# A change to a kernel

A Trainium2 kernel in raw Bass. Each change is traced through the code before it is run; then its result is given, and at the end why.

## The inputs

The reference program's inputs, by name, type and shape:

~~~text
x: float32 [128, 64, 128]
ctx_1024: float32 [128, 64, 128]
mask_BxS2_if1: int32 [128, 64]
mask_Bx1xSxS2_ik1: int32 [128, 1, 64, 64]
g_xattn: float32 [2]
g_ffn: float32 [2]
L0_xattn_Wq: float32 [128, 128]
L0_xattn_bq: float32 [128]
L0_xattn_Wk: float32 [128, 128]
L0_xattn_bk: float32 [128]
L0_xattn_Wv: float32 [128, 128]
L0_xattn_bv: float32 [128]
L0_xattn_Wo: float32 [128, 128]
L0_xattn_bo: float32 [128]
L0_ffn_gate_w: float32 [64, 128]
L0_ffn_gate_bias: float32 [64]
L0_ffn_eg_w: float32 [64, 64, 128]
L0_ffn_eu_w: float32 [64, 64, 128]
L0_ffn_ed_w: float32 [64, 128, 64]
L0_ffn_sg_w: float32 [128, 128]
L0_ffn_su_w: float32 [128, 128]
L0_ffn_sd_w: float32 [128, 128]
L1_xattn_Wq: float32 [128, 128]
L1_xattn_Wk: float32 [128, 128]
L1_xattn_Wv: float32 [128, 128]
L1_xattn_Wo: float32 [128, 128]
L1_xattn_bo: float32 [128]
L1_ffn_gate_w: float32 [8, 128]
L1_ffn_gate_up_proj: float32 [8, 1024, 128]
L1_ffn_down_proj: float32 [8, 128, 512]
~~~

## The kernel

This version passes the check below. Parts that the changes do not touch are left out, as marked.

~~~python
from contextlib import ExitStack
import numpy as np
import concourse.bass as bass
from concourse import mybir
F32 = mybir.dt.float32
F32R = mybir.dt.float32r
BF16 = mybir.dt.bfloat16
I32 = mybir.dt.int32
ACT = mybir.ActivationFunctionType
ALU = mybir.AluOpType
AX = mybir.AxisListType
P = 128
# ... lines 13 to 18 stand in the diff
EPS = 1e-5
MASKED = -1e30
# ... lines 21 to 32 left out
ROUTED = 8
# ... lines 34 to 36 left out
QUAD = 4
# ... lines 38 to 41 left out
QUARTER = ROUTED_PAIRS // QUARTERS
# ... lines 43 to 50 left out
def need(eng, sem, value, before=0):
    if isinstance(value, int) and value <= 0:
        return
    eng.wait_ge(sem, value + before)
class Step:
    def __init__(self, i, off, count, per=2):
        self.i, self.off, self.count, self.per = i, off, count, per
    def n(self, k=0):
        return self.i * self.per + (self.off + k)
    def times(self, m, k=0, plus=0):
        return self.i * (self.per * m) + (m * (self.off + k) + plus)
# ... lines 62 to 65 left out
    def parity(self, k=0):
        return (self.off + k) % 2
    def of_parity(self, m, k=0):
        return self.i * m + m * ((self.off + k) // 2 + 1)
    def has(self, k=0):
        return not isinstance(self.i, int) or 0 <= self.n(k) < self.count
# ... lines 72 to 81 left out
        step(Step(0, j, QUADS, 4))
def build(nc, A, rotary, out):
# ... lines 84 to 90 stand in the diff
        def sb(name, shape, dt=F32):
            return stack.enter_context(nc.sbuf_tensor(name, shape, dt))
        def sem(name):
            return stack.enter_context(nc.semaphore(name))
        x_res = sb("x_res", [P, PAIRS, H])
# ... lines 96 to 99 left out
        ident = sb("ident", [P, P])
        head_mask = sb("head_mask", [P, HEADS])
        half_mask = sb("half_mask", [P, HP])
        spread = sb("spread", [P, 2, S], BF16)
        future = sb("future", [P, 2, S])
        cos_sin = sb("cos_sin", [P, 2, 2, S])
        gates = sb("gates", [P, 4])
        tanh_g = sb("tanh_g", [P, 4])
# ... lines 108 to 114 stand in the diff
        tick = sb("tick", [1, 1])
        bias_rot = sb("bias_rot", [P, 2, 2, S])
        bias_v = sb("bias_v", [P, H])
        bias_o = sb("bias_o", [P, H])
        both_hi = sb("both_hi", [P, 2, CHUNKS, P], F32R)
        both_lo = sb("both_lo", [P, 2, CHUNKS, P], F32R)
        gate_hi, up_hi = both_hi[:, 0], both_hi[:, 1]
# ... lines 122 to 128 stand in the diff
        router = sb("router", [P, E1])
        descend = sb("descend", [P, E1])
        number = sb("number", [P, ROW_BLOCKS])
        spare_row = sb("spare_row", [P, BLOCKS], I32)
        earlier = sb("earlier", [P, P], BF16)
# ... lines 134 to 144 left out
        def area(*shape, parts=P):
            size = int(np.prod(shape))
            view = arena[0:parts, spot[0]:spot[0] + size]
            spot[0] += size
            if len(shape) == 2:
                view = view.rearrange("p (a b) -> p a b", a=shape[0])
            elif len(shape) == 3:
                view = view.rearrange("p (a b c) -> p a b c", a=shape[0], b=shape[1])
# ... lines 153 to 175 stand in the diff
        masked = [sb(f"masked{i}", [P, 2, S], BF16) for i in range(2)]
# ... lines 177 to 257 left out
        ps_s = stack.enter_context(nc.psum_tensor("ps_s", [P, 1024], F32))
        ps_t = stack.enter_context(nc.psum_tensor("ps_t", [P, 1024], F32))
        ps = [stack.enter_context(nc.psum_tensor(f"ps_{n}", [P, 512], F32)) for n in "abcd"]
        ps_a, ps_b, ps_c, ps_d = ps
# ... lines 262 to 272 left out
        consts = sem("consts_built")
        const_dma = sem("constants_loaded")
        x_in = [sem(f"x_loaded{c}") for c in range(4)]
        bias_link = sem("bias_rotated")
# ... lines 277 to 286 stand in the diff
                     "sentinels", "stats_done",
                     "x_norm", "x_turned", "x_hi", "x_lo", "logits", "squashed", "rt", "weights_turned", "weight_t",
                     "w_stored", "wide0", "wide1", "wide2",
                     "gate_up", "silu", "gated", "hidden", "down", "y_kept", "y_turned", "x_new",
                     "chosen", "ranked", "placed", "tables", "turned_tables", "rows_filled", "rows", "sent", "weights",
# ... lines 292 to 303 stand in the diff
                        "hidden", "h_turned", "h_t", "y", "y_kept", "y_out0", "y_out1", "y_in0", "y_in1", "mixed",
# ... lines 305 to 307 left out
        rows_dram = nc.dram_tensor("expert_rows", [BLOCKS * P, H + 1], F32).ap()
        sent_dram = nc.dram_tensor("routed_rows", [ROW_BLOCKS * P, H], F32).ap()
        back_dram = nc.dram_tensor("routed_results", [ROW_BLOCKS * P, H], F32).ap()
        y_dram = nc.dram_tensor("expert_results", [TOP1 * TOKENS + BLOCKS * P, H], F32).ap()
        block = stack.enter_context(nc.Block())
# ... lines 313 to 319 stand in the diff
            if L == 1:
                experts_done(eng)
            for j, n in enumerate(("Wq", "Wk", "Wv", "Wo")):
                eng.dma_start(w_nat[:, j, :], W[n]).then_inc(s["small_in"], 16)
            bo = A[f"L{L}_xattn_bo"]
            eng.dma_start(bias_o[:], bo.partition_broadcast(P)).then_inc(s["small_in"], 16)
            if L == 0:
                eng.dma_start(bias_v[:], A["L0_xattn_bv"].partition_broadcast(P)).then_inc(s["small_in"], 16)
# ... lines 328 to 333 left out
        def attn_stream(eng, L, s):
            had = BEFORE[L]
            if L == 0:
                eng.wait_ge(consts, CONSTS)
            fill = sent_dram.rearrange("(n p) d -> p n d", p=P)
            per_pair = ROW_BLOCKS // PAIRS
            def step(p):
                if not p.has():
                    return
# ... lines 343 to 361 stand in the diff
            if L == 0:
                for kind, w, shared in (("gate", "eg_w", "sg_w"), ("up", "eu_w", "su_w"), ("down", "ed_w", "sd_w")):
                    full, sh = A[f"L0_ffn_{w}"], A[f"L0_ffn_{shared}"]
                    for j in range(8):
                        if kind == "down":
                            src = full[8 * j:8 * j + 8].rearrange("e h i -> h e i")
                        else:
                            src = full[8 * j:8 * j + 8].rearrange("(c e) i h -> (e i) c h", e=2)
                        jobs.append((src, 4, kind, 4 * j))
                    jobs.append((sh, 1, kind, 32))
            else:
                gup, dp = A["L1_ffn_gate_up_proj"], A["L1_ffn_down_proj"]
                for kind in ("gate", "up", "down"):
                    for e in range(8):
                        if kind == "down":
                            src = dp[e]
                        else:
                            at = 512 * (kind == "up")
                            src = gup[e, at:at + 512, :].rearrange("(c p) h -> p c h", p=P)
# ... lines 381 to 387 left out
        def moe_loads(eng, L, m):
# ... lines 389 to 395 left out
            for j, (src, n, kind, c) in enumerate(stage_jobs(L)):
                need(eng, m["w_turned"], j + 2 - STAGES if j >= STAGES else 0)
                buf, _ = stage_of(L, j)
                dst = stage[buf][:, 0:n, :]
                if kind == "down" and L == 0 and n == 4:
                    dst = dst.rearrange("p c (e i) -> p (c e) i", e=2)
# ... lines 402 to 495 left out
        def attn_pool(eng, L, s):
            had = BEFORE[L]
            g = nc.gpsimd
# ... lines 499 to 512 stand in the diff
                    need(eng, s["x_mid"], p.n(-1), had["x_mid"])
                    need(eng, s["k_blocks"], p.times(2, 2) if p.has(1) else 2 * PAIRS, had["k_blocks"])
                    row = x_res[:, bass.ds(p.n(-2), 1), :].squeeze(1)
                    g.tensor_tensor(row, row, bias_o[:], ALU.add).then_inc(s["x_new"], 1)
                if p.has(2):
                    par = p.parity()
                    if L == 0:
# ... lines 520 to 540 stand in the diff
        def dense_pool(eng, m):
            g = nc.gpsimd
            eng.wait_ge(sa[0]["x_new"], PAIRS)
            eng.wait_ge(sa[0]["heads_t"], PAIRS)
# ... lines 545 to 549 left out
            eng.wait_ge(m["rows_filled"], 16 * PAIRS)
# ... lines 551 to 600 left out
        def _(pool):
            g = nc.gpsimd
            g.memset(ident[:], 0.0).then_inc(consts, 1)
            g.memset(head_mask[:], 1.0).then_inc(consts, 1)
            g.memset(spread[:], 0.0).then_inc(consts, 1)
# ... lines 606 to 612 stand in the diff
            count_up = arena[:, 0:ROW_BLOCKS].bitcast(I32)
            g.iota(count_up, [[1, ROW_BLOCKS]], channel_multiplier=0).then_inc(consts, 1)
# ... lines 615 to 621 stand in the diff
            g.affine_select(out=earlier[:], in_=earlier[:], compare_op=ALU.is_ge, fill=0.0, base=-1,
                            pattern=[[1, P]], channel_multiplier=-1).then_inc(consts, 1)
            g.affine_select(out=ident[:], in_=ident[:], compare_op=ALU.not_equal, fill=1.0, base=0,
                            pattern=[[-1, P]], channel_multiplier=1).then_inc(consts, 1)
            g.affine_select(out=head_mask[:], in_=head_mask[:], compare_op=ALU.is_ge, fill=0.0, base=0,
                            pattern=[[-HD, HEADS]], channel_multiplier=1).then_inc(consts, 1)
            g.affine_select(out=spread[:], in_=spread[:], compare_op=ALU.not_equal, fill=MASKED, base=0,
                            pattern=[[0, 2], [-1, S]], channel_multiplier=1).then_inc(consts, 1)
            g.affine_select(out=upper[:], in_=upper[:], compare_op=ALU.is_ge, fill=0.0, base=-INTER0,
# ... lines 631 to 642 stand in the diff
            attn_pool(pool, 0, sa[0])
# ... lines 644 to 647 left out
        def attn_pe_setup(eng, L, s):
            had = BEFORE[L]
            t = nc.tensor
            if L == 0:
                eng.wait_ge(consts, CONSTS)
            else:
                experts_done(eng)
            eng.wait_ge(s["small_in"], had["small_in"] + SMALL[L])
# ... lines 656 to 717 stand in the diff
                    need(eng, s[f"ctx{q}"], p.of_parity(16, 3), had[f"ctx{q}"])
                    need(eng, s["heads_out"], p.times(2, -1), had["heads_out"])
# ... lines 720 to 732 stand in the diff
                    need(eng, s["v_blocks"], p.times(2), had["v_blocks"])
                    if p.has(3):
# ... lines 735 to 743 stand in the diff
            t = nc.tensor
            E = EXPERTS[L]
            eng.wait_ge(m["router_in"], 32 if L == 0 else 16)
            t.transpose(misc_ps[:, 0:E], gw_nat[0:E, :], ident[0:E, 0:E]).then_inc(m["w_turned"], 1)
# ... lines 748 to 1041 left out
        def attn_act(eng, L, s):
            had = BEFORE[L]
            a = nc.scalar
# ... lines 1045 to 1074 stand in the diff
            a = nc.scalar
            E = EXPERTS[L]
            eng.wait_ge(m["w_turned"], 1)
            if L == 0:
                a.copy(router_hi[:, 0:E], misc_ps[:, 0:E]).then_inc(m["w_hi"], 1)
            else:
                a.copy(router[:], misc_ps[:, 0:E]).then_inc(m["w_hi"], 1)
            for j, (_, n, kind, c) in enumerate(stage_jobs(L)):
                eng.wait_ge(m["w_turned"], j + 2)
                dst = {"gate": gate_hi, "up": up_hi, "down": down}[kind]
                ins = a.copy(dst[:, c:c + n, :].rearrange("p c h -> p (c h)"), setup_ps[j % 4][:, 0:P * n])
# ... lines 1086 to 1198 left out
        def layer_norm_scales(eng, s, k):
# ... lines 1200 to 1214 left out
            v.reciprocal(rstd[:], ln_tmp[:, 0, :]).then_inc(norm_link, 1)
            eng.wait_ge(norm_link, 7 * k + 7)
        def attn_dve_setup(eng, L, s):
            had = BEFORE[L]
            v = nc.vector
            eng.wait_ge(s["small_in"], had["small_in"] + SMALL[L])
            if L == 0:
# ... lines 1222 to 1230 stand in the diff
                    src = ps_a[:, P * j:P * j + P].rearrange("p (h j r) -> p h r j", h=HEADS, r=2)
                    for half in range(2):
                        for ab in range(2):
                            dst = wqk[:, 2 * ab + j, :].rearrange("p (h r j) -> p h r j", h=HEADS, r=2)
                            v.tensor_copy(dst[:, :, half, :], src[:, :, (half + ab) % 2, :])
                rows = bias_row.rearrange("p q (h j r) -> p q h r j", h=HEADS, r=2)
                for ab in range(2):
                    for half in range(2):
                        dst = bias_perm[:, ab].rearrange("p q (h r j) -> p q h r j", h=HEADS, r=2)
                        for q in range(2):
                            ins = v.tensor_copy(dst[:, q, :, half, :], rows[:, q, :, (half + ab) % 2, :])
                        ins.then_inc(s["bias_turned"], 1)
            else:
                v.tensor_copy(wqk[:, 0:2, :].rearrange("p a b -> p (a b)"), ps_a[:, 0:2 * P])
# ... lines 1245 to 1269 stand in the diff
            v = nc.vector
            if L == 0:
                E = EXPERTS[0]
                eng.wait_ge(consts, CONSTS)
# ... lines 1274 to 1277 left out
        def split_weights(eng, L, m):
            v = nc.vector
            n_lo = 0
            for j, (_, n, kind, c) in enumerate(stage_jobs(L)):
# ... lines 1282 to 1286 left out
                v.tensor_tensor(lo[:, c:c + n, :].rearrange("p c h -> p (c h)"), setup_ps[j % 4][:, 0:P * n],
                                hi[:, c:c + n, :].bitcast(F32).rearrange("p c h -> p (c h)"), ALU.subtract)\
                 .then_inc(m["w_lo"], 1)
        def attn_dve(eng, L, s):
# ... lines 1291 to 1299 stand in the diff
                     .then_inc(s["row_max"], 1)
                if p.has(4):
                    need(eng, s["turned_in"], p.n(3), had["turned_in"])
                    v.tensor_scalar(x_norm[par], x_res[:, bass.ds(p.n(4), 1), :].squeeze(1),
                                    mean[:, bass.ds(p.n(4), 1)], rstd[:, bass.ds(p.n(4), 1)],
                                    ALU.subtract, ALU.mult).then_inc(s["x_norm"], 1)
# ... lines 1306 to 1315 stand in the diff
                    row = x_res[:, bass.ds(p.n(-2), 1), :].squeeze(1)
                    v.tensor_tensor(row, ps_d[:, P:2 * P], row, ALU.add).then_inc(s["x_mid"], 1)
                if p.has(-3):
                    need(eng, s["x_new"], p.n(-2), had["x_new"])
                    v.bn_stats(stats[:, bass.ds(p.n(-3), 1), :].squeeze(1),
# ... lines 1321 to 1377 stand in the diff
            C, E, K = CHUNKS, EXPERTS[0], TOP0
# ... lines 1379 to 1522 left out
                    v.tensor_tensor(row_of[:, pairs, :], in_block, quad_row, ALU.bitwise_or).then_inc(m["rows"], 1)
# ... lines 1524 to 1810 left out
                v.tensor_copy(slot_now[par][0][:, 0:1], slots[:, bass.ds(pair, 1), par]).then_inc(m["rows"], 1)
# ... lines 1812 to 1893 left out
~~~

## The check

Each version is built for the chip and then run in the instruction-level simulator with its race detector on. The run must end, and the outputs must be finite and agree with the reference within bounds. A version can fail by a data race, a semaphore race, a deadlock, NaN or inf, wrong values, a read of memory that it has not written, or a refusal by the build. The simulator fills memory that was never written with NaN and refuses most reads of bytes that still belong to an earlier tile.

## Change 1, to the kernel above

~~~diff
--- before.py
+++ after.py
@@ -13,6 +13,7 @@
 B, S, H = 128, 64, 128
 HEADS, HD = 16, 8
 HP = HEADS // 2
+V_COLS = 2 * 2 * HD + 2
 PAIRS = B * S // P
 TILES = B * S // 512
 NT = 4
@@ -84,7 +85,7 @@
     x_dram = A["x"].rearrange("b s d -> (b s) d").rearrange("(n p) d -> p n d", p=P)
     o_dram = out.rearrange("b s d -> (b s) d").rearrange("(n p) d -> p n d", p=P)
     ctx_dram = A["ctx_1024"].rearrange("b s d -> (b s) d")
-    keep0_dram = A["mask_BxS2_if1"]
+    keep0_dram = A["mask_BxS2_if1"].rearrange("b s -> (b s)")
     keep1_dram = A["mask_Bx1xSxS2_ik1"].rearrange("b u q k -> (b u q) k")
     stack = ExitStack()
     with stack:
@@ -108,7 +109,7 @@
         gw_nat = sb("gw_nat", [64, H])
         wqk = sb("wqk", [P, 4, H])
         wv = sb("wv", [P, H])
-        wo = sb("wo", [P, 2, 2, H])
+        wo = sb("wo", [P, H])
         bias_col = sb("bias_col", [P, 4])
         one = sb("one", [1, 1])
         upper = sb("upper", [P, 1])
@@ -122,7 +123,6 @@
         gate_lo, up_lo = both_lo[:, 0], both_lo[:, 1]
         down = sb("down", [P, CHUNKS, P])
         w_nat = down[:, 0:4, :]
-        wo_nat = down[:, 4:6, :].rearrange("p h (c g d) -> p h c g d", c=2, g=HP)
         bias_row = down[0:1, 6:8, :]
         bias_perm = down[0:1, 8:12, :].rearrange("p (a q) h -> p a q h", a=2)
         stage = [sb(f"stage{i}", [P, 4, P]) for i in range(3)]
@@ -153,23 +153,23 @@
             elif len(shape) == 4:
                 view = view.rearrange("p (a b c d) -> p a b c d", a=shape[0], b=shape[1], c=shape[2])
             return view
-        q_halves = [area(2, 2, S) for _ in range(2)]
+        qk_rot = [area(2, P) for _ in range(2)]
         k_blocks = [area(2, HP, S) for _ in range(2)]
-        scores = [area(HP, 2, S) for _ in range(2)]
+        scores = [area(HEADS, S) for _ in range(2)]
         probs_t = area(HP, P)
         x_norm = [area(H) for _ in range(2)]
         ctx_in = [area(H) for _ in range(2)]
         xc_t = [area(2, P) for _ in range(2)]
-        k_rot = [area(P) for _ in range(2)]
-        v_blocks = [area(HP, 2, 2 * HD + 1) for _ in range(2)]
+        v_blocks = [area(HP, V_COLS) for _ in range(2)]
         rot_terms = area(2, 2, P)
         rot_sum = area(2, P)
         row_max = [area(HEADS) for _ in range(2)]
         row_rsum = area(HEADS)
-        heads_out = [area(2, HP, HD) for _ in range(2)]
+        heads_out = [area(H) for _ in range(2)]
         heads_t = area(P)
-        keep_in = [area(S).bitcast(I32) for _ in range(2)]
-        stage += [scores[i][:, 4 * h:4 * h + 4].rearrange("p g b k -> p g (b k)") for i in range(2) for h in range(2)]
+        keep_in = [area(2 * S).bitcast(I32).rearrange("p (b k) -> p b k", b=2) for _ in range(2)]
+        stage += [scores[i][:, HP * h:HP * h + HP].rearrange("p (c j) k -> p c (j k)", j=2)
+                  for i in range(2) for h in range(2)]
         stage.append(probs_t[:, 0:4])
         STAGES = len(stage)
         assert spot[0] <= 10480, spot
@@ -277,10 +277,10 @@
         out_done = sem("out_stored")
         staged = [sem(f"weights_staged{i}") for i in range(STAGES)]
         tanh_done = sem("tanh_of_gates")
-        names_attn = ["small_in", "w_turned", "wo_arranged", "bias_turned", "attn_ready",
+        names_attn = ["small_in", "w_turned", "bias_turned", "bias_v_kept", "attn_ready",
                       "stats_done", "cleared",
                       "x_norm", "ctx0", "ctx1", "keep0", "keep1", "turned_in", "xc_t", "projected", "v_projected", "rot_terms",
-                      "rot_sum", "q_halves", "k_rot", "k_blocks", "v_blocks", "masked", "qk", "row_max", "shifted", "exp",
+                      "rot_sum", "qk_rot", "k_blocks", "v_blocks", "masked", "qk", "row_max", "shifted", "exp",
                       "p_turned", "probs_t", "pv", "rsum", "heads_out", "heads_turned", "heads_t", "y", "x_mid",
                       "x_new"]
         names_moe = ["w_turned", "w_hi", "w_lo", "w_down", "router_in",
@@ -292,12 +292,13 @@
                      "q_in0", "q_in1", "q_in2", "q_in3", "q_turned", "q_hi", "q_lo", "q_both", "q_silu", "q_hidden",
                      "q_hidden_turned", "q_hidden_t", "q_y", "q_y_kept", "q_out0", "q_out1", "q_out2", "q_out3",
                      "back0", "back1", "back2", "back3", "back4", "mixed"]
+        CLEARED = 6
         sa = [{n: sem(f"a_{n}") for n in names_attn}]
         sa.append(dict(sa[0], stats_done=sem("a1_stats_done")))
         BEFORE = [dict.fromkeys(names_attn, 0), dict.fromkeys(names_attn, PAIRS)]
-        BEFORE[1].update(small_in=160, w_turned=3, wo_arranged=2, attn_ready=1, cleared=10, q_halves=2 * PAIRS,
-                         k_blocks=2 * PAIRS, v_blocks=2 * PAIRS, masked=2 * PAIRS, heads_out=2 * PAIRS,
-                         ctx0=8 * PAIRS, ctx1=8 * PAIRS, keep0=16 * PAIRS, keep1=16 * PAIRS)
+        BEFORE[1].update(small_in=160, w_turned=5, attn_ready=1, cleared=CLEARED,
+                         k_blocks=2 * PAIRS, v_blocks=2 * PAIRS, heads_out=2 * PAIRS,
+                         ctx0=8 * PAIRS, ctx1=8 * PAIRS, keep0=8 * PAIRS, keep1=8 * PAIRS)
         names_sparse = ["w_turned", "w_hi", "w_lo", "w_down", "router_in", "stats_done",
                         "x_norm", "x_turned", "x_t", "logits", "exp", "rt", "rows",  "scattered0",
                         "scattered1", "block_in0", "block_in1", "b_turned", "x_hi", "x_lo", "gate_up", "silu",
@@ -313,7 +314,7 @@
         def experts_done(eng):
             eng.wait_ge(sm[0]["x_new"], TILES)
             eng.wait_ge(sm[0]["mixed"], ROUTED_PAIRS * TOP0)
-        CONSTS = 26
+        CONSTS = 27
         SENT_EARLY = 16 * TOP1 * PART_PAIRS // 2
         def attn_loads(eng, L, s):
             W = {n: A[f"L{L}_xattn_{n}"] for n in ("Wq", "Wk", "Wv", "Wo")}
@@ -343,19 +344,19 @@
                 need(eng, s["turned_in"], p.n(-1), had["turned_in"])
                 eng.dma_start(ctx_in[p.parity()], ctx_dram[bass.ds(p.times(P), P), :])\
                    .then_inc(s[f"ctx{p.parity()}"], 16)
-                need(eng, s["masked"], p.times(2, -1), had["masked"])
+                need(eng, s["masked"], p.n(-1), had["masked"])
                 keep = s[f"keep{p.parity()}"]
                 if L == 0:
                     eng.dma_start(fill[:, bass.ds(p.times(per_pair), per_pair), :],
                                   filler[:, 0:H].unsqueeze(1).to_broadcast([P, per_pair, H]))\
                        .then_inc(sm[0]["rows_filled"], 16)
-                    for b in range(2):
-                        eng.dma_start(keep_in[p.parity()][64 * b:64 * b + 64, :],
-                                      keep0_dram[bass.ds(p.times(2, plus=b), 1), :].squeeze(0)
-                                      .partition_broadcast(64)).then_inc(keep, 16)
+                    eng.dma_start(keep_in[p.parity()].rearrange("p b k -> p (b k)"),
+                                  keep0_dram[bass.ds(p.times(P), P)].partition_broadcast(P)).then_inc(keep, 16)
                 else:
-                    eng.dma_start(keep_in[p.parity()], keep1_dram[bass.ds(p.times(P), P), :])\
-                       .then_inc(keep, 16)
+                    for h in range(2):
+                        eng.dma_start(keep_in[p.parity()][S * h:S * h + S],
+                                      keep1_dram[bass.ds(p.times(P), P), :].rearrange("(b q) k -> q b k", b=2))\
+                           .then_inc(keep, 16)
             run_steps(eng, step, 0, 4, 59, PAIRS - 1, PAIRS)
         def stage_jobs(L):
             jobs = []
@@ -499,14 +500,11 @@
             if L == 1:
                 experts_done(eng)
             for i in range(2):
-                g.memset(q_halves[i], 0.0).then_inc(s["cleared"], 1)
                 g.memset(v_blocks[i], 0.0).then_inc(s["cleared"], 1)
-                g.memset(masked[i][:], 0.0).then_inc(s["cleared"], 1)
-            eng.wait_ge(s["cleared"], had["cleared"] + 6)
+            eng.wait_ge(s["cleared"], had["cleared"] + 2)
             for i in range(2):
-                for b in range(2):
-                    g.memset(v_blocks[i][64 * b:64 * b + 64, :, b, 2 * HD:2 * HD + 1], 1.0).then_inc(s["cleared"], 1)
-            eng.wait_ge(s["cleared"], had["cleared"] + 10)
+                for j in range(2):
+                    g.memset(v_blocks[i][S * j:S * j + S, :, 4 * HD + j:4 * HD + j + 1], 1.0).then_inc(s["cleared"], 1)
             eng.wait_ge(s["attn_ready"], had["attn_ready"] + 1)
             def step(p):
                 if p.has(-2):
@@ -520,21 +518,14 @@
                         need(eng, s["rot_sum"], p.n(3), had["rot_sum"])
                         need(eng, s["qk"], p.n(1), had["qk"])
                         need(eng, s["k_blocks"], p.times(2, 2), had["k_blocks"])
-                        g.tensor_tensor(k_rot[par], rot_sum[:, 1, :], bias_rot[:, 1].rearrange("p b s -> p (b s)"),
-                                        ALU.add).then_inc(s["k_rot"], 1)
-                        need(eng, s["k_rot"], p.n(3), had["k_rot"])
-                        for half in range(2):
-                            rows = slice(S * half, S * half + S)
-                            g.tensor_tensor(q_halves[par][rows, :, half, :],
-                                            rot_sum[rows, 0, :].rearrange("p (b s) -> p b s", b=2),
-                                            bias_rot[rows, 0], ALU.add).then_inc(s["q_halves"], 1)
-                        need(eng, s["q_halves"], p.times(2, 3), had["q_halves"])
-                    need(eng, s["k_rot"], p.n(3), had["k_rot"])
+                        g.tensor_tensor(qk_rot[par], rot_sum, bias_rot[:].rearrange("p q b s -> p q (b s)"), ALU.add)\
+                         .then_inc(s["qk_rot"], 1)
+                    need(eng, s["qk_rot"], p.n(3), had["qk_rot"])
                     need(eng, s["qk"], p.n(1), had["qk"])
                     need(eng, s["x_new"], p.n(-1), had["x_new"])
                     for b in range(2):
                         g.tensor_tensor(k_blocks[par][:, b],
-                                        k_rot[par][:, S * b:S * b + S].unsqueeze(1).to_broadcast([P, HP, S]),
+                                        qk_rot[par][:, 1, S * b:S * b + S].unsqueeze(1).to_broadcast([P, HP, S]),
                                         half_mask[:].unsqueeze(2).to_broadcast([P, HP, S]), ALU.mult)\
                          .then_inc(s["k_blocks"], 1)
             run_steps(eng, step, -2, 4, 59, PAIRS + 1, PAIRS)
@@ -606,7 +597,6 @@
             g.memset(future[:], 1.0).then_inc(consts, 1)
             g.memset(one[:], 1.0).then_inc(consts, 1)
             g.memset(upper[:], 1.0).then_inc(consts, 1)
-            g.memset(wo[:], 0.0).then_inc(consts, 1)
             g.memset(earlier[:], 1.0).then_inc(consts, 1)
             g.memset(all_ones[:], 1.0).then_inc(consts, 1)
             g.memset(filler[:], 0.0).then_inc(consts, 1)
@@ -615,7 +605,7 @@
             g.iota(spare_row[:], [[P, BLOCKS]], base=TOP1 * TOKENS, channel_multiplier=1).then_inc(consts, 1)
             for k in range(TOP1):
                 g.iota(targets[:, :, k], [[P, PAIRS]], base=k * TOKENS, channel_multiplier=1).then_inc(consts, 1)
-            pool.wait_ge(consts, 14)
+            pool.wait_ge(consts, 13)
             g.tensor_copy(number[:], count_up).then_inc(consts, 1)
             g.iota(filler[:, H:H + 1].bitcast(I32), [[1, 1]], base=NO_ROW, channel_multiplier=0)\
              .then_inc(consts, 1)
@@ -631,12 +621,16 @@
                             pattern=[[0, 1]], channel_multiplier=1).then_inc(consts, 1)
             g.affine_select(out=future[:], in_=future[:], compare_op=ALU.is_ge, fill=0.0, base=-1,
                             pattern=[[S, 2], [1, S]], channel_multiplier=-1).then_inc(consts, 1)
-            pool.wait_ge(consts, 22)
+            pool.wait_ge(consts, 21)
             g.tensor_scalar(descend[:], number[:, 0:E1], -1.0, float(E1), ALU.mult, ALU.add).then_inc(consts, 1)
             g.affine_select(out=head_mask[:], in_=head_mask[:], compare_op=ALU.is_ge, fill=0.0, base=HD - 1,
                             pattern=[[HD, HEADS]], channel_multiplier=-1).then_inc(consts, 1)
             g.affine_select(out=spread[:], in_=spread[:], compare_op=ALU.not_equal, fill=MASKED, base=-S,
                             pattern=[[0, 2], [-1, S]], channel_multiplier=1).then_inc(consts, 1)
+            for h in range(2):
+                rows = slice(S * h, S * h + S)
+                pool.wait_ge(consts, CONSTS - 3 + h)
+                g.tensor_copy(future[rows, 1 - h, :], future[rows, h, :]).then_inc(consts, 1)
             pool.wait_ge(consts, CONSTS - 1)
             g.tensor_tensor(half_mask[:], head_mask[:, 0:HP], head_mask[:, HP:HEADS], ALU.add).then_inc(consts, 1)
             pool.wait_ge(consts, CONSTS)
@@ -656,62 +650,65 @@
             for j in range(3):
                 mm = t.transpose(ps_a[:, P * j:P * j + P], w_nat[:, j, :], ident[:])
             mm.then_inc(s["w_turned"], 1)
-            eng.wait_ge(s["wo_arranged"], had["wo_arranged"] + 2)
-            for j in range(2):
-                mm = t.transpose(ps_b[:, P * j:P * j + P], wo_nat[:, j].rearrange("p c g d -> p (c g d)"), ident[:])
-            mm.then_inc(s["w_turned"], 1)
+            t.transpose(ps_b[:, 0:P], w_nat[:, 3, :], ident[:]).then_inc(s["w_turned"], 1)
             if L == 0:
-                eng.wait_ge(s["bias_turned"], had["bias_turned"] + 4)
+                t.transpose(ps_b[:, P:2 * P], bias_v[:], ident[:]).then_inc(s["w_turned"], 1)
+                eng.wait_ge(s["bias_turned"], 4)
                 for j in range(4):
                     mm = t.matmul(ps_c[:, j:j + 1], bias_perm[0:1, j // 2, j % 2, :], one[0:1, 0:1],
                                   start=True, stop=True)
                 mm.then_inc(s["w_turned"], 1)
+                eng.wait_ge(s["bias_v_kept"], 2)
+                t.matmul(ps_b[:, 2 * P:3 * P], bias_v[:], wo[:], start=True, stop=True).then_inc(s["w_turned"], 1)
         def attn_pe(eng, L, s):
             had = BEFORE[L]
             t = nc.tensor
             eng.wait_ge(s["attn_ready"], had["attn_ready"] + 1)
-            eng.wait_ge(s["cleared"], had["cleared"] + 10)
+            eng.wait_ge(s["cleared"], had["cleared"] + CLEARED)
+            def scores_of(par):
+                quarters = [(h, b) for h in range(2) for b in range(2)]
+                def dst(h, b):
+                    return ps_s[S * b:S * b + S, 512 * h:512 * h + 512]
+                for h, b in quarters:
+                    rows = slice(S * h, S * h + S)
+                    t.matmul(dst(h, b), spread[rows, 0, :], masked[par][rows, b, :].unsqueeze(1).to_broadcast([S, HP, S]),
+                             start=True, stop=True, skip_group_check=True)
+                for h, b in quarters:
+                    rows = slice(S * h, S * h + S)
+                    mm = t.matmul(dst(h, b), qk_rot[par][rows, 0, S * b:S * b + S],
+                                  k_blocks[par][rows, b].rearrange("p g k -> p (g k)"), start=False, stop=True,
+                                  skip_group_check=True)
+                mm.then_inc(s["qk"], 1)
             def step(p):
                 par = p.parity()
                 if p.has():
-                    need(eng, s["q_halves"], p.times(2, 1), had["q_halves"])
                     need(eng, s["k_blocks"], p.times(2, 1), had["k_blocks"])
-                    need(eng, s["masked"], p.times(2, 1), had["masked"])
+                    need(eng, s["masked"], p.n(1), had["masked"])
                     need(eng, s["shifted"], p.n(), had["shifted"])
+                if p.has(2):
+                    need(eng, s["xc_t"], p.n(3), had["xc_t"])
+                    freed = "rot_terms" if L == 0 else "qk_rot"
+                    need(eng, s[freed], p.n(2), had[freed])
+                    for j in range(4 if L == 0 else 2):
+                        mm = t.matmul(ps_b[:, P * j:P * j + P], wqk[:, j, :], xc_t[par][:, j % 2, :],
+                                      start=True, stop=True)
+                    mm.then_inc(s["projected"], 1)
+                if p.has():
+                    scores_of(par)
+                if p.has(1):
+                    need(eng, s["xc_t"], p.n(2), had["xc_t"])
+                    need(eng, s["v_blocks"], p.times(2, 1), had["v_blocks"])
+                    by_half = wv[:].rearrange("p (c j d) -> p c j d", j=2, d=HD)
                     for b in range(2):
-                        t.matmul(ps_s[:, 512 * b:512 * b + 512], spread[:].rearrange("p a s -> p (a s)"),
-                                 masked[par][:, b, :].unsqueeze(1).to_broadcast([P, HP, S]),
-                                 start=True, stop=True, skip_group_check=True)
-                        mm = t.matmul(ps_s[:, 512 * b:512 * b + 512], q_halves[par][:, b].rearrange("p h s -> p (h s)"),
-                                      k_blocks[par][:, b].rearrange("p g k -> p (g k)"), start=False, stop=True,
-                                      skip_group_check=True)
-                    mm.then_inc(s["qk"], 1)
+                        for j in range(2):
+                            mm = t.matmul(ps_c[S * j:S * j + S, S * b:S * b + S],
+                                          xc_t[p.parity(1)][:, 1, S * b:S * b + S], by_half[:, :, j, :],
+                                          start=True, stop=True)
+                    mm.then_inc(s["v_projected"], 1)
                 if p.has(-2):
                     need(eng, s["heads_out"], p.times(2, -1), had["heads_out"])
                     need(eng, s["x_mid"], p.n(-2), had["x_mid"])
-                    t.transpose(ps_d[:, 0:P], heads_out[par].rearrange("p b g d -> p (b g d)"), ident[:])\
-                     .then_inc(s["heads_turned"], 1)
-                if p.has(-1):
-                    need(eng, s["exp"], p.n(), had["exp"])
-                    need(eng, s["probs_t"], p.n(-1), had["probs_t"])
-                    q = p.parity(-1)
-                    for hp in range(HP):
-                        mm = t.transpose(ps_t[:, P * hp:P * hp + P],
-                                         scores[q][:, hp].rearrange("p b k -> p (b k)"), ident[:])
-                    mm.then_inc(s["p_turned"], 1)
-                if p.has(-2):
-                    need(eng, s["heads_t"], p.n(-1), had["heads_t"])
-                    for b in range(2):
-                        rows = slice(S * b, S * b + S)
-                        for h in range(2):
-                            mm = t.matmul(ps_d[rows, P:2 * P], heads_t[:, S * h:S * h + S], wo[:, b, h, :],
-                                          start=(h == 0), stop=(h == 1))
-                    mm.then_inc(s["y"], 1)
-                if p.has(1):
-                    need(eng, s["xc_t"], p.n(2), had["xc_t"])
-                    need(eng, s["v_blocks"], p.times(2, 1), had["v_blocks"])
-                    t.matmul(ps_c[:, 0:P], xc_t[p.parity(1)][:, 1, :], wv[:], start=True, stop=True)\
-                     .then_inc(s["v_projected"], 1)
+                    t.transpose(ps_d[:, 0:P], heads_out[par], ident[:]).then_inc(s["heads_turned"], 1)
                 if p.has(3):
                     q = p.parity(3)
                     need(eng, s["x_norm"], p.n(4), had["x_norm"])
@@ -720,13 +717,16 @@
                     need(eng, s["xc_t"], p.n(3), had["xc_t"])
                     t.transpose(ps_a[:, 0:P], x_norm[q], ident[:])
                     t.transpose(ps_a[:, P:2 * P], ctx_in[q], ident[:]).then_inc(s["turned_in"], 1)
-                if p.has(2):
-                    need(eng, s["xc_t"], p.n(3), had["xc_t"])
-                    need(eng, s["rot_terms" if L == 0 else "k_rot"], p.n(2), had["rot_terms" if L == 0 else "k_rot"])
-                    for j in range(4 if L == 0 else 2):
-                        mm = t.matmul(ps_b[:, P * j:P * j + P], wqk[:, j, :], xc_t[par][:, j % 2, :],
-                                      start=True, stop=True)
-                    mm.then_inc(s["projected"], 1)
+                if p.has(-1):
+                    need(eng, s["exp"], p.n(), had["exp"])
+                    need(eng, s["probs_t"], p.n(-1), had["probs_t"])
+                    flat = scores[p.parity(-1)].rearrange("p r k -> p (r k)")
+                    for c in range(HP):
+                        mm = t.transpose(ps_t[:, P * c:P * c + P], flat[:, P * c:P * c + P], ident[:])
+                    mm.then_inc(s["p_turned"], 1)
+                if p.has(-2):
+                    need(eng, s["heads_t"], p.n(-1), had["heads_t"])
+                    t.matmul(ps_d[:, P:2 * P], heads_t, wo[:], start=True, stop=True).then_inc(s["y"], 1)
                 if p.has(-1):
                     q = p.parity(-1)
                     need(eng, s["probs_t"], p.n(), had["probs_t"])
@@ -735,9 +735,9 @@
                         need(eng, s["xc_t"], p.n(4), had["xc_t"])
                     else:
                         need(eng, s["heads_out"], p.times(2, -1), had["heads_out"])
-                    for hp in range(HP):
-                        mm = t.matmul(ps_a[:, 34 * hp:34 * hp + 34], probs_t[:, hp, :],
-                                      v_blocks[q][:, hp].rearrange("p b c -> p (b c)"), start=True, stop=True)
+                    for c in range(HP):
+                        mm = t.matmul(ps_a[:, V_COLS * c:V_COLS * c + V_COLS], probs_t[:, c, :], v_blocks[q][:, c, :],
+                                      start=True, stop=True)
                     mm.then_inc(s["pv"], 1)
             run_steps(eng, step, -3, 4, 59, PAIRS + 1, PAIRS)
         def moe_pe_setup(eng, L, m):
@@ -1045,30 +1045,34 @@
             scale = SCALES[L]
             def step(p):
                 par = p.parity()
+                if p.has():
+                    need(eng, s["v_projected"], p.n(1), had["v_projected"])
+                    need(eng, s["pv"], p.n(-1), had["pv"])
+                    for j in range(2):
+                        rows = slice(S * j, S * j + S)
+                        dst = v_blocks[par][rows, :, 0:4 * HD].rearrange("p c (b j d) -> p c b j d", b=2, j=2)[:, :, :, j, :]
+                        a.copy(dst, ps_c[rows, 0:P].rearrange("p (b c d) -> p c b d", b=2, c=HP))\
+                         .then_inc(s["v_blocks"], 1)
+                if L == 1 and p.has(2):
+                    need(eng, s["projected"], p.n(3), had["projected"])
+                    need(eng, s["qk"], p.n(1), had["qk"])
+                    need(eng, s["k_blocks"], p.times(2, 1), had["k_blocks"])
+                    a.copy(qk_rot[par].rearrange("p q t -> p (q t)"), ps_b[:, 0:2 * P]).then_inc(s["qk_rot"], 1)
                 if p.has(-2):
                     need(eng, s["heads_turned"], p.n(-1), had["heads_turned"])
                     need(eng, s["y"], p.n(-2), had["y"])
                     a.copy(heads_t, ps_d[:, 0:P]).then_inc(s["heads_t"], 1)
+                if p.has(3):
+                    need(eng, s["turned_in"], p.n(4), had["turned_in"])
+                    need(eng, s["v_projected"], p.n(2), had["v_projected"])
+                    a.copy(xc_t[p.parity(3)].rearrange("p a b -> p (a b)"), ps_a[:, 0:2 * P]).then_inc(s["xc_t"], 1)
                 if p.has(-1):
                     need(eng, s["p_turned"], p.n(), had["p_turned"])
                     need(eng, s["pv"], p.n(-1), had["pv"])
                     a.copy(probs_t.rearrange("p a b -> p (a b)"), ps_t[:]).then_inc(s["probs_t"], 1)
-                if p.has(3):
-                    need(eng, s["turned_in"], p.n(4), had["turned_in"])
-                    need(eng, s["v_projected"], p.n(2), had["v_projected"])
-                    a.copy(xc_t[p.parity(3)].rearrange("p a b -> p (a b)"), ps_a[:, 0:2 * P]).then_inc(s["xc_t"], 1)
-                if L == 1 and p.has(2):
-                    need(eng, s["projected"], p.n(3), had["projected"])
-                    need(eng, s["qk"], p.n(1), had["qk"])
-                    for half in range(2):
-                        rows = slice(S * half, S * half + S)
-                        a.copy(q_halves[par][rows, :, half, :], ps_b[rows, 0:P].rearrange("p (b s) -> p b s", b=2))\
-                         .then_inc(s["q_halves"], 1)
-                    need(eng, s["k_blocks"], p.times(2, 1), had["k_blocks"])
-                    a.copy(k_rot[par], ps_b[:, P:2 * P]).then_inc(s["k_rot"], 1)
                 if p.has():
                     need(eng, s["shifted"], p.n(1), had["shifted"])
-                    flat = scores[par].rearrange("p g b k -> p (g b k)")
+                    flat = scores[par].rearrange("p r k -> p (r k)")
                     a.activation(flat, flat, ACT.Exp, scale=scale).then_inc(s["exp"], 1)
             run_steps(eng, step, -3, 4, 59, PAIRS + 1, PAIRS)
         def moe_act_setup(eng, L, m):
@@ -1222,9 +1226,6 @@
                 eng.wait_ge(tanh_done, 1)
             else:
                 experts_done(eng)
-            by_head = w_nat[:, 3, :].rearrange("p (h g d) -> p h g d", g=HP, h=2)
-            for copy in range(2):
-                v.tensor_copy(wo_nat[:, :, copy], by_head).then_inc(s["wo_arranged"], 1)
             eng.wait_ge(s["w_turned"], had["w_turned"] + 1)
             if L == 0:
                 for j in range(2):
@@ -1245,25 +1246,28 @@
             v.tensor_copy(wv[:], ps_a[:, 2 * P:3 * P])
             eng.wait_ge(s["w_turned"], had["w_turned"] + 2)
             eng.wait_ge(consts, CONSTS)
-            for b in range(2):
-                rows = slice(S * b, S * b + S)
-                v.tensor_scalar(wo[rows, b].rearrange("p a b -> p (a b)"), ps_b[rows, 0:2 * P],
-                                tanh_g[rows, L:L + 1], None, ALU.mult)
+            scaled = v.tensor_scalar(wo[:], ps_b[:, 0:P], tanh_g[:, L:L + 1], None, ALU.mult)
             last = v.tensor_scalar(bias_o[:], bias_o[:], tanh_g[:, L:L + 1], None, ALU.mult)
             if L == 0:
-                eng.wait_ge(s["w_turned"], had["w_turned"] + 3)
+                scaled.then_inc(s["bias_v_kept"], 1)
+                last.then_inc(bias_link, 1)
+                eng.wait_ge(s["w_turned"], 3)
+                v.tensor_copy(bias_v[:], ps_b[:, P:2 * P]).then_inc(s["bias_v_kept"], 1)
+                eng.wait_ge(s["w_turned"], 4)
                 eng.wait_ge(const_dma, 16)
                 v.tensor_copy(bias_col[:], ps_c[:, 0:4]).then_inc(bias_link, 1)
-                eng.wait_ge(bias_link, 1)
+                eng.wait_ge(bias_link, 2)
                 for q in range(2):
                     v.tensor_scalar(bias_rot[:, q].rearrange("p b s -> p (b s)"),
                                     cos_sin[:, 0].rearrange("p b s -> p (b s)"), bias_col[:, q:q + 1], None, ALU.mult)\
                      .then_inc(bias_link, 1)
-                eng.wait_ge(bias_link, 3)
+                eng.wait_ge(bias_link, 4)
                 for q in range(2):
                     flat = bias_rot[:, q].rearrange("p b s -> p (b s)")
-                    last = v.scalar_tensor_tensor(flat, cos_sin[:, 1].rearrange("p b s -> p (b s)"),
-                                                  bias_col[:, 2 + q:3 + q], flat, ALU.mult, ALU.add)
+                    v.scalar_tensor_tensor(flat, cos_sin[:, 1].rearrange("p b s -> p (b s)"),
+                                           bias_col[:, 2 + q:3 + q], flat, ALU.mult, ALU.add)
+                eng.wait_ge(s["w_turned"], 5)
+                last = v.tensor_tensor(bias_o[:], bias_o[:], ps_b[:, 2 * P:3 * P], ALU.add)
             last.then_inc(s["attn_ready"], 1)
             eng.wait_ge(s["attn_ready"], had["attn_ready"] + 1)
         def moe_dve_setup(eng, L, m):
@@ -1291,9 +1295,14 @@
             had = BEFORE[L]
             v = nc.vector
             m = sm[L]
-            eng.wait_ge(s["cleared"], had["cleared"] + 10)
             def step(p):
                 par = p.parity()
+                if L == 0 and p.has(2):
+                    need(eng, s["projected"], p.n(3), had["projected"])
+                    need(eng, s["rot_sum"], p.n(2), had["rot_sum"])
+                    v.tensor_tensor(rot_terms, ps_b[:].rearrange("p (a q t) -> p a q t", a=2, q=2),
+                                    cos_sin[:].rearrange("p a b s -> p a (b s)").unsqueeze(2)
+                                    .to_broadcast([P, 2, 2, P]), ALU.mult).then_inc(s["rot_terms"], 1)
                 if p.has():
                     need(eng, s["qk"], p.n(1), had["qk"])
                     v.tensor_reduce(row_max[par], ps_s[:].rearrange("p (r k) -> p r k", k=S), AX.X, ALU.max)\
@@ -1306,10 +1315,8 @@
                 if p.has():
                     need(eng, s["row_max"], p.n(1), had["row_max"])
                     need(eng, s["p_turned"], p.n(-1), had["p_turned"])
-                    v.tensor_tensor(scores[par].rearrange("p g b k -> p b g k"),
-                                    ps_s[:].rearrange("p (b g k) -> p b g k", b=2, g=HP),
-                                    row_max[par].rearrange("p (b g) -> p b g", b=2).unsqueeze(3)
-                                    .to_broadcast([P, 2, HP, S]), ALU.subtract)\
+                    v.tensor_tensor(scores[par], ps_s[:].rearrange("p (r k) -> p r k", k=S),
+                                    row_max[par].unsqueeze(2).to_broadcast([P, HEADS, S]), ALU.subtract)\
                      .then_inc(s["shifted"], 1)
                 if p.has(-2):
                     need(eng, s["y"], p.n(-1), had["y"])
@@ -1321,57 +1328,33 @@
                                x_res[:, bass.ds(p.n(-3), 1), :].squeeze(1)).then_inc(m["stats_done"], 1)
                 if p.has(1):
                     q = p.parity(1)
-                    need(eng, s[f"keep{q}"], p.of_parity(32 if L == 0 else 16, 1), had[f"keep{q}"])
+                    need(eng, s[f"keep{q}"], p.of_parity(16 if L == 0 else 32, 1), had[f"keep{q}"])
                     need(eng, s["qk"], p.n(), had["qk"])
-                    for b in range(2):
-                        rows = slice(S * b, S * b + S)
-                        if L == 0:
-                            ins = v.scalar_tensor_tensor(masked[q][rows, b, :], keep_in[q][rows, :], 0.0,
-                                                         future[rows, b, :], ALU.is_equal, ALU.max)
-                        else:
-                            ins = v.tensor_scalar(masked[q][rows, b, :], keep_in[q][rows, :], 0.0, None, ALU.is_equal)
-                        ins.then_inc(s["masked"], 1)
-                if L == 0 and p.has(2):
-                    need(eng, s["projected"], p.n(3), had["projected"])
-                    need(eng, s["rot_sum"], p.n(2), had["rot_sum"])
-                    v.tensor_tensor(rot_terms, ps_b[:].rearrange("p (a q t) -> p a q t", a=2, q=2),
-                                    cos_sin[:].rearrange("p a b s -> p a (b s)").unsqueeze(2)
-                                    .to_broadcast([P, 2, 2, P]), ALU.mult).then_inc(s["rot_terms"], 1)
-                if p.has(1):
-                    q = p.parity(1)
-                    need(eng, s["v_projected"], p.n(2), had["v_projected"])
-                    need(eng, s["pv"], p.n(), had["pv"])
-                    for b in range(2):
-                        rows = slice(S * b, S * b + S)
-                        dst = v_blocks[q][rows, :, b, 0:2 * HD].rearrange("p g (h d) -> p g h d", h=2)
-                        src = ps_c[rows, 0:P].rearrange("p (h g d) -> p g h d", g=HP, h=2)
-                        if L == 0:
-                            ins = v.tensor_tensor(dst, src, bias_v[rows, :]
-                                                  .rearrange("p (h g d) -> p g h d", g=HP, h=2),
-                                                  ALU.add)
-                        else:
-                            ins = v.tensor_copy(dst, src)
-                        ins.then_inc(s["v_blocks"], 1)
+                    if L == 0:
+                        ins = v.scalar_tensor_tensor(masked[q][:], keep_in[q], 0.0, future[:], ALU.is_equal, ALU.max)
+                    else:
+                        ins = v.tensor_scalar(masked[q][:], keep_in[q], 0.0, None, ALU.is_equal)
+                    ins.then_inc(s["masked"], 1)
                 if L == 0 and p.has(2):
                     need(eng, s["rot_terms"], p.n(3), had["rot_terms"])
-                    need(eng, s["q_halves"], p.times(2, 2), had["q_halves"])
+                    need(eng, s["qk_rot"], p.n(2), had["qk_rot"])
                     v.tensor_tensor(rot_sum, rot_terms[:, 0], rot_terms[:, 1], ALU.add)\
                      .then_inc(s["rot_sum"], 1)
                 if p.has(-1):
                     q = p.parity(-1)
                     need(eng, s["pv"], p.n(), had["pv"])
                     need(eng, s["heads_out"], p.times(2, -1), had["heads_out"])
-                    sums = ps_a[:, 0:34 * HP].rearrange("p (r c) -> p r c", c=2 * HD + 1)
-                    v.reciprocal(row_rsum, sums[:, :, 2 * HD]).then_inc(s["rsum"], 1)
+                    by_chunk = ps_a[:, 0:V_COLS * HP].rearrange("p (c v) -> p c v", v=V_COLS)
+                    by_head = row_rsum.rearrange("p (c j) -> p c j", j=2)
+                    v.reciprocal(by_head, by_chunk[:, :, 4 * HD:]).then_inc(s["rsum"], 1)
                     need(eng, s["rsum"], p.n(), had["rsum"])
                     need(eng, s["heads_turned"], p.n(-2), had["heads_turned"])
-                    for h in range(2):
-                        rows = slice(S * h, S * h + S)
-                        src = ps_a[rows, 0:34 * HP].rearrange("p (g b c) -> p g b c", g=HP, b=2)
-                        v.tensor_tensor(heads_out[q][rows].rearrange("p b g d -> p g b d"),
-                                        src[:, :, :, HD * h:HD * h + HD],
-                                        row_rsum[rows].rearrange("p (g b) -> p g b", g=HP).unsqueeze(3)
-                                        .to_broadcast([S, HP, 2, HD]), ALU.mult).then_inc(s["heads_out"], 1)
+                    for b in range(2):
+                        rows = slice(S * b, S * b + S)
+                        src = by_chunk[rows, :, 2 * HD * b:2 * HD * b + 2 * HD].rearrange("p c (j d) -> p c j d", j=2)
+                        v.tensor_tensor(heads_out[q][rows].rearrange("p (c j d) -> p c j d", c=HP, j=2), src,
+                                        by_head[rows].unsqueeze(3).to_broadcast([S, HP, 2, HD]), ALU.mult)\
+                         .then_inc(s["heads_out"], 1)
             run_steps(eng, step, -4, 4, 59, PAIRS + 2, PAIRS)
         def dense_dve(eng, m):
             v = nc.vector
~~~

### Trace

1. Hunks in the diff's order.
- `V_COLS` = 34; `keep0_dram` becomes flat; `wo` shrinks to [P, H]; `wo_nat` is gone.
- Arena: `qk_rot` replaces `q_halves` and `k_rot`; `scores`, `v_blocks`, `heads_out`, `keep_in` and the `stage` views change shape.
- Semaphores: `wo_arranged`, `q_halves`, `k_rot` go; `qk_rot`, `bias_v_kept` come. `CLEARED` = 6, `CONSTS` = 27, new `BEFORE` values.
- Mask loads; Pool clears; one Pool add for `qk_rot`; two `future` copies.
- PE setup: the `bias_v` transpose and product, both in `ps_b`. PE step: reordered, scores in 64-row tiles, V into `ps_c` halves.
- ACT takes over `v_blocks`. DVE setup folds the V bias into `bias_o`; the DVE step is reordered.

2. Constants. One memset leaves and two copies arrive: 26 - 1 + 2 = 27. The copies wait for 24 and 25, and `half_mask` waits for 26. The earlier waits drop from 14 to 13 and from 22 to 21, matching the removed `wo` memset. For rows 0-63 block 0 is causal and is copied to block 1; for rows 64-127 block 1 is copied to block 0. Each copy stays in its own partitions behind a full count. Counts and contents agree.

3. Arena and stages. `q_halves` took 2×256 and `qk_rot` takes 2×256; `k_rot` frees 256; `keep_in` grows by 128; `v_blocks` stays at 272. The total falls by 128 elements. A stage view is [P, 8, 64] seen as [P, 4, 128], the shape that `stage[buf][:, 0:n, :]` needs.

4. Masks. L0 loads flat elements 128p to 128p+127, two batches of 64, onto every partition: 16 per pair, 8·PAIRS per parity. L1 does two DMAs, 32 per pair, and DVE waits for `of_parity(16 if L == 0 else 32, 1)`. Reuse of `keep_in` waits for `masked` >= p-1, so pair p-2 has been consumed. `masked` is now written in full, so its lost memset is not missed. Its reuse waits for `qk` >= p, which covers pair p-1.

5. Do the score tiles collide or clear each other's bits? `dst(h, b)` uses bank h and partitions 64b to 64b+63; operands start at 64h. Each `start=True` clears one bank × two quadrants, and the four are distinct. The Trainium skill's PSUM page forbids different row tiles in one bank at once; here bank h sees only row tile h. The sum over 64h+8g+d gives head 8h+g, and DVE reads `(r k)` in that order. No conflict is found.

6. V and PV. `ps_c[64j+k, 64b+8c+d]` holds head 2c+j; ACT puts it at `(c, b, j, d)` on rows j. Transposed probabilities have rows (j, k), so the other j block must be zero, as the memset leaves it. The ones at 32+j give each head's sum. DVE takes columns 16b to 16b+15 on rows b: head order c, j, d. 34·8 = 272 columns fit a bank. ACT has no `cleared` wait, but `v_projected` comes from PE, which waited for `had["cleared"] + CLEARED`, 2 memsets + 4 ones.

7. Does the new order deadlock? First trips: at p=-3 PE turns pair 0 into `ps_a` and ACT copies it; at p=-2 projection 0 waits for `xc_t` >= 1, already posted at ACT trip -3. `x_norm` for pair 0 comes from DVE trip -4. At p=-1 V of pair 0 is projected, and ACT trip 0 evacuates it.
Middle, p=10: PE needs `k_blocks` 22 (Pool trip 8), `masked` 11 (DVE trip 9), `shifted` 10 (DVE trip 9). Projection 12 needs `xc_t` 13 and `rot_terms` 12, both from trip 9. V of pair 11 needs `v_blocks` 22: ACT trip 10, from PE trip 9. `probs_t` 10 follows `p_turned` 10. Pool trip 10 waits for `x_mid` 9 from DVE trip 10, after PE's `y`.
Last, p=64: PV of pair 63 needs V of pair 63. `probs_t` 64 is ACT work behind the trip-63 `v_blocks` copies on a strict FIFO, and the copy must complete for `exp` and `p_turned` to bring it. Every trip draws on earlier production, so no cycle appears.

8. Reuse of `qk_rot[par]`: L0 Pool waits for `qk` p+1 and `k_blocks` 2(p+2); L1 ACT waits for `qk` p+1 and `k_blocks` 2(p+1). Both cover pair p. PE reads the Q half after `k_blocks`, whose producer waited for `qk_rot`.

9. Setup counts at L0. PE posts `w_turned` 1 (three transposes), 2 (`wo`), 3 (`bias_v`), 4 (`ps_c`), 5 (product); `BEFORE` has 5. `bias_link` runs 1, 2, then 4. `bias_v_kept` reaches 2 before the product reads `wo` and `bias_v`. The folding is sound, since normalised probabilities sum to one, and `wo` already carries tanh.

10. Are the accesses to bank `ps_b` ordered in that setup? PE issues `t.transpose(ps_b[:, 0:P], ...)` with increment 2, then at once `t.transpose(ps_b[:, P:2 * P], bias_v[:], ident[:])` with increment 3. Nothing separates them. DVE waits only for `had["w_turned"] + 2`, then `scaled = v.tensor_scalar(wo[:], ps_b[:, 0:P], ...)` reads the same bank on all four quadrants. Its next wait, for 3, comes after that read. PE's wait for `bias_turned` stands after the second transpose and orders nothing before it; the `consts` wait concerns Pool. So the PE write of columns 128-255 and the DVE read of columns 0-127 are unordered. The Trainium skill's PSUM page says such a pair on one bank × quadrant collides even on disjoint columns, and that the guard must be by bank. The old setup posted once, after both transposes.

11. Is the overlap likely in time? After `w_turned` 1, DVE makes the `wqk` and `bias_perm` copies before it reads `ps_b`, while PE needs only two transposes. An overlap would be unusual, so a check by simulated time could miss it; a check by ordering would not. The later product write is safe: `bias_v_kept` 2 follows DVE's copy out of `ps_b`.

12. Weighing. Loops, counts, values and space hold on the printed lines; `setup_ps` and its waits are left out. The one gap is the unordered same-bank pair in the L0 setup, met before the first step. The forecast is a race report on `ps_b`, with real room for a pass if only bytes or actual overlap are compared.

Verdict before the run: it fails with a data race (chance of passing: 46 in 100).

### Result

The version failed with a data race.

~~~text
PsumBankConflict: PSUM bank conflict (core 0): DVE READ(ps_b) and the earlier PE WRITE(ps_b) both use PSUM bank 5, partitions 0-31, and nothing orders them: the earlier instruction is PE instruction #5 and engine DVE is only synchronized with PE instructions through #4.
Prior Instruction I-3589 :  PE Matmult out=[dt.float32@ps_b_set+128:[[512, 128], [1, 128]]] in=[dt.float32@ident_set:[[128, 128], [1, 128]], dt.float32@bias_v_set:[[128, 128], [1, 128]]] start_tensor_calc=True stop_tensor_calc=True is_transpose=True tile_size=(128, 128) tile_position=(0, 0)  update:S[a_w_turned]++1
Current Instruction I-19400 : DVE TensorScalarPtr wait:S[consts_built]>=27 out=[dt.float32@wo_set:[[128, 128], [1, 128]]] in=[dt.float32@ps_b_set:[[512, 128], [1, 128]], dt.float32@tanh_g_set:[[4, 128], [1, 1]]] op0=AluOpType.mult reverse0=False op1=AluOpType.bypass reverse1=False apply_transpose=False is_tensor_scalar_addr=False is_scalar_tensor_tensor=False is_tensor_tensor_scan=False negate_second_output=False  update:S[a_bias_v_kept]++1
~~~

## Trying a fix

Step 10 found it: the read is `scaled`, released by `w_turned` 2, which covers PE only through #4. PE instruction #5, the `bias_v` transpose at `ps_b+128`, posts `w_turned` 3. DVE must therefore wait for 3 at L0 before its first `ps_b` read.

~~~diff
--- before.py
+++ after.py
@@ -1245,5 +1245,5 @@
                 v.tensor_copy(wqk[:, 0:2, :].rearrange("p a b -> p (a b)"), ps_a[:, 0:2 * P])
             v.tensor_copy(wv[:], ps_a[:, 2 * P:3 * P])
-            eng.wait_ge(s["w_turned"], had["w_turned"] + 2)
+            eng.wait_ge(s["w_turned"], had["w_turned"] + (3 if L == 0 else 2))
             eng.wait_ge(consts, CONSTS)
             scaled = v.tensor_scalar(wo[:], ps_b[:, 0:P], tanh_g[:, L:L + 1], None, ALU.mult)
~~~

At L0 both transposes into `ps_b` are now finished before `scaled` reads it. PE posts 3 before it waits for anything from DVE, so no cycle arises. The product still waits for `bias_v_kept` 2, and L1 still waits for 7. No count or space changes. The remaining risk is a fault in the reordered steps that this setup conflict hid, partly on left-out lines; the printed waits there appear sound. Chance of passing: 77 in 100.

The patched version passed the check.

The pass confirms that the count of 3 orders the L0 read after the second transpose, and the check reports no second fault behind it. The wait on DVE is one way to order the pair, not the only one: a wait on PE for `bias_v_kept` 1 before the second transpose would order it the other way round. The patched version was not run on a chip. The patch cures the fault and keeps the whole change. It gives up only the overlap of that transpose with DVE's scaling, and leaves the later `eng.wait_ge(s["w_turned"], 3)` redundant. The printed setup shows no other place to mend.

## Why change 1 failed

Ordering is owed by bank and quadrant, not by address; the rule is on the Trainium skill's PSUM page. Before the change, both `ps_b` transposes preceded the single increment that DVE awaited. By that page a chip raises `PSUM_COLLISION`, with wrong data, if the two accesses overlap; whether they would overlap in time was not run.

The trace in hindsight. The forecast was right, and step 10 decided it. Step 11's doubt, that "a check by simulated time could miss it", is settled: the message objects to missing order. Step 12's allowance for a pass falls with it.

Step 7 holds where it says that `x_norm` for pair 0 comes from DVE trip -4, and in its claim that at p=10 PE needs `masked` 11 from DVE trip 9. The memset and copy count of step 2 gives 27, which the message repeats as the count of `consts_built`. Step 12 notes that `setup_ps` was left out; the finding does not rest on it, and the patched version passed with those lines in place.

To carry over. When a change adds a second PE write to a PSUM bank after the write whose increment another engine awaits, check that the later write is ordered with that engine's access wherever the two share a 32-partition quadrant, even if the columns are disjoint. Either the reader's count covers the later write, or PE waits for the read before it issues that write.
